# Rebalanced on-chip memory: output-projection weights split evenly between early and late halves, a dedicated staging buffer for the projection phase, moved finish-phase buffers, and page loads issued earlier

A Trainium2 kernel in raw Bass, reviewed for correctness before it was run.

## The reference

~~~python
import numpy as np
import jax
import jax.numpy as jnp
def _softmax(x, axis=-1):
    return jax.nn.softmax(x, axis=axis)
def _gelu(x):
    return jax.nn.gelu(x, approximate=True)
def _silu(x):
    return jax.nn.silu(x)
def _sigmoid(x):
    return jax.nn.sigmoid(x)
def _layernorm(x, axis=-1, eps=1e-05):
    m = jnp.mean(x, axis=axis, keepdims=True)
    v = jnp.var(x, axis=axis, keepdims=True)
    return (x - m) / jnp.sqrt(v + eps)
def _scatter_add(tgt, idx, src, axis=0):
    return tgt.at[idx].add(src)
def _segment_sum(src, seg, n):
    return jax.ops.segment_sum(src, seg, n)
kernel_name = 'mk_cond_resid_d4_seqx_r8_086851'
def setup_inputs(seed: int=0):
    np.random.seed(seed)
    _w = jnp.asarray
    def _rec_inputs():
        import jax
        import jax.numpy as jnp
        _rk = jax.random.key(seed)
        x = -0.0005207 + 1.001 * jax.random.normal(jax.random.fold_in(_rk, 1), (64, 32, 512), jnp.float32)
        _lenS = 32 - jax.random.randint(jax.random.fold_in(_rk, 7), (64,), 0, max(1, 32 // 4) + 1, jnp.int32)
        _lenS2 = 32 - jax.random.randint(jax.random.fold_in(_rk, 8), (64,), 0, max(1, 32 // 4) + 1, jnp.int32)
        itok_Bx16_0_63 = jax.random.randint(jax.random.fold_in(_rk, 11), (64, 16), 0, 64, jnp.int32)
        itok_B_207_1644 = jax.random.randint(jax.random.fold_in(_rk, 12), (64,), 207, 1645, jnp.int32)
        itok_B_0_7 = jax.random.randint(jax.random.fold_in(_rk, 13), (64,), 0, 8, jnp.int32)
        itok_B_0_23 = jax.random.randint(jax.random.fold_in(_rk, 14), (64,), 0, 24, jnp.int32)
        itok_B_4_50 = jax.random.randint(jax.random.fold_in(_rk, 15), (64,), 4, 51, jnp.int32)
        return (x, itok_Bx16_0_63, itok_B_207_1644, itok_B_0_7, itok_B_0_23, itok_B_4_50)
    x, itok_Bx16_0_63, itok_B_207_1644, itok_B_0_7, itok_B_0_23, itok_B_4_50 = _rec_inputs()
    def _L0_cond_setup():
        import jax, jax.numpy as jnp
        import numpy as np
        B, S, HID = (4, 128, 512)
        D, HQ, HK = (128, 32, 8)
        PAGES, PSIZE, NPP = (64, 32, 16)
        THETA = 10000.0
        EPS = 1e-06
        SCALE = 1.0 / float(np.sqrt(D))
        def _rmsnorm(t, w):
            var = jnp.mean(t * t, axis=-1, keepdims=True)
            return t * jax.lax.rsqrt(var + EPS) * w
        def _rope(t, pos):
            inv_freq = 1.0 / THETA ** (jnp.arange(0, D, 2, dtype=jnp.float32) / D)
            freqs = pos[..., None].astype(jnp.float32) * inv_freq
            cos = jnp.cos(freqs)[:, :, None, :]
            sin = jnp.sin(freqs)[:, :, None, :]
            t1, t2 = (t[..., :D // 2], t[..., D // 2:])
            return jnp.concatenate([t1 * cos - t2 * sin, t2 * cos + t1 * sin], axis=-1)
        key = jax.random.key(seed)
        ks = jax.random.split(key, 10)
        x = jax.random.normal(ks[0], (B, S, HID), jnp.float32)
        Wq = jax.random.normal(ks[1], (HQ * D, HID), jnp.float32) * 0.02
        Wk = jax.random.normal(ks[2], (HK * D, HID), jnp.float32) * 0.02
        Wv = jax.random.normal(ks[3], (HK * D, HID), jnp.float32) * 0.02
        Wo = jax.random.normal(ks[4], (HID, HQ * D), jnp.float32) * 0.02
        q_norm_w = jax.random.uniform(ks[5], (D,), jnp.float32)
        k_norm_w = jax.random.uniform(ks[6], (D,), jnp.float32)
        k_cache = jax.random.normal(ks[7], (PAGES, PSIZE, HK, D), jnp.float32)
        v_cache = jax.random.normal(ks[8], (PAGES, PSIZE, HK, D), jnp.float32)
        block_table = jnp.arange(B * NPP, dtype=jnp.int32).reshape(B, NPP)
        cache_seqlens = jax.random.randint(ks[9], (B,), 0, 475).astype(jnp.int32)
        return dict(x=x, Wq=Wq, Wk=Wk, Wv=Wv, Wo=Wo, q_norm_w=q_norm_w, k_norm_w=k_norm_w, k_cache=k_cache, v_cache=v_cache, block_table=block_table, cache_seqlens=cache_seqlens)
    _L0_cond_all = _L0_cond_setup()
    _L0_cond_in = {k: v for k, v in _L0_cond_all.items() if k in ('Wq', 'Wk', 'Wv', 'Wo', 'q_norm_w', 'k_norm_w', 'k_cache', 'v_cache')}
    del _L0_cond_all
    def _L1_cond_setup():
        import jax, jax.numpy as jnp
        import numpy as np
        TOP_K = 2
        LANG_BIAS = 5.0
        SCALING = 32.0 / 16.0
        LANGUAGE_PAD_ID = -1
        key = jax.random.key(seed)
        ks = jax.random.split(key, 6)
        B, T, D, O, E, R = (4, 256, 512, 512, 8, 16)
        x = jax.random.normal(ks[0], (B, T, D), dtype=jnp.float32)
        language_ids = jax.random.randint(ks[1], (B,), 0, E).astype(jnp.int64)
        W = jax.random.normal(ks[2], (O, D), dtype=jnp.float32) * (1.0 / np.sqrt(D))
        Wr = jax.random.normal(ks[3], (E, D), dtype=jnp.float32) * (1.0 / np.sqrt(D))
        A = jax.random.normal(ks[4], (E, R, D), dtype=jnp.float32) * (1.0 / np.sqrt(D))
        Bm = jax.random.normal(ks[5], (O, R), dtype=jnp.float32) * 0.0
        Bm = jnp.broadcast_to(Bm, (E, O, R)) + jax.random.normal(ks[5], (E, O, R), dtype=jnp.float32) * 0.02
        return {'x': x, 'language_ids': language_ids, 'W': W, 'Wr': Wr, 'A': A, 'B': Bm}
    _L1_cond_all = _L1_cond_setup()
    _L1_cond_in = {k: v for k, v in _L1_cond_all.items() if k in ('W', 'Wr', 'A', 'B')}
    del _L1_cond_all
    def _L2_cond_setup():
        import jax, jax.numpy as jnp
        import numpy as np
        R = 16
        ALPHA = 32
        SCALING = ALPHA / R
        SLOTS = 32
        IN_F = 512
        OUT_F = 512
        B, T = (8, 128)
        key = jax.random.key(seed)
        k1, k2, k3, k4, k5, k6 = jax.random.split(key, 6)
        x = jax.random.normal(k1, (B, T, IN_F), dtype=jnp.float32)
        adapter_mapping = jax.random.randint(k2, (B,), 0, SLOTS, dtype=jnp.int32)
        W = jax.random.normal(k3, (OUT_F, IN_F), dtype=jnp.float32) * 0.02
        b = jax.random.normal(k4, (OUT_F,), dtype=jnp.float32) * 0.02
        lora_As = jax.random.normal(k5, (SLOTS, IN_F, R), dtype=jnp.float32) * 0.02
        lora_Bs = jax.random.normal(k6, (SLOTS, R, OUT_F), dtype=jnp.float32) * 0.02
        return {'x': x, 'adapter_mapping': adapter_mapping, 'W': W, 'b': b, 'lora_As': lora_As, 'lora_Bs': lora_Bs}
    _L2_cond_all = _L2_cond_setup()
    _L2_cond_in = {k: v for k, v in _L2_cond_all.items() if k in ('W', 'b', 'lora_As', 'lora_Bs')}
    del _L2_cond_all
    def _L3_cond_setup():
        import jax, jax.numpy as jnp
        import numpy as np
        RANK = 16
        ALPHA = 16.0
        SCALING = ALPHA / RANK
        key = jax.random.key(seed)
        k1, k2, k3, k4 = jax.random.split(key, 4)
        batch, n_tok, d_in, d_out, n_adapters, rank = (8, 256, 512, 512, 64, RANK)
        x = jax.random.normal(k1, (batch, n_tok, d_in), dtype=jnp.float32)
        A = jax.random.normal(k2, (n_adapters, d_out, rank), dtype=jnp.float32) * 0.02
        B = jax.random.normal(k3, (n_adapters, rank, d_in), dtype=jnp.float32)
        adapter_ids = jax.random.randint(k4, (batch,), 0, n_adapters, dtype=jnp.int32)
        return {'x': x, 'A': A, 'B': B, 'adapter_ids': adapter_ids}
    _L3_cond_all = _L3_cond_setup()
    _L3_cond_in = {k: v for k, v in _L3_cond_all.items() if k in ('A', 'B')}
    del _L3_cond_all
    return {'x': x, 'itok_Bx16_0_63': itok_Bx16_0_63, 'itok_B_207_1644': itok_B_207_1644, 'itok_B_0_7': itok_B_0_7, 'itok_B_0_23': itok_B_0_23, 'itok_B_4_50': itok_B_4_50, 'L0_cond_Wq': _L0_cond_in['Wq'], 'L0_cond_Wk': _L0_cond_in['Wk'], 'L0_cond_Wv': _L0_cond_in['Wv'], 'L0_cond_Wo': _L0_cond_in['Wo'], 'L0_cond_q_norm_w': _L0_cond_in['q_norm_w'], 'L0_cond_k_norm_w': _L0_cond_in['k_norm_w'], 'L0_cond_k_cache': _L0_cond_in['k_cache'], 'L0_cond_v_cache': _L0_cond_in['v_cache'], 'L1_cond_W': _L1_cond_in['W'], 'L1_cond_Wr': _L1_cond_in['Wr'], 'L1_cond_A': _L1_cond_in['A'], 'L1_cond_B': _L1_cond_in['B'], 'L2_cond_W': _L2_cond_in['W'], 'L2_cond_b': _L2_cond_in['b'], 'L2_cond_lora_As': _L2_cond_in['lora_As'], 'L2_cond_lora_Bs': _L2_cond_in['lora_Bs'], 'L3_cond_A': _L3_cond_in['A'], 'L3_cond_B': _L3_cond_in['B']}
def reference(x, itok_Bx16_0_63, itok_B_207_1644, itok_B_0_7, itok_B_0_23, itok_B_4_50, L0_cond_Wq, L0_cond_Wk, L0_cond_Wv, L0_cond_Wo, L0_cond_q_norm_w, L0_cond_k_norm_w, L0_cond_k_cache, L0_cond_v_cache, L1_cond_W, L1_cond_Wr, L1_cond_A, L1_cond_B, L2_cond_W, L2_cond_b, L2_cond_lora_As, L2_cond_lora_Bs, L3_cond_A, L3_cond_B):
    import jax
    import jax.numpy as jnp
    def _L0_cond_ref(x, Wq, Wk, Wv, Wo, q_norm_w, k_norm_w, k_cache, v_cache, block_table, cache_seqlens):
        import jax, jax.numpy as jnp
        import numpy as np
        B, S, HID = (4, 128, 512)
        D, HQ, HK = (128, 32, 8)
        PAGES, PSIZE, NPP = (64, 32, 16)
        THETA = 10000.0
        EPS = 1e-06
        SCALE = 1.0 / float(np.sqrt(D))
        def _rmsnorm(t, w):
            var = jnp.mean(t * t, axis=-1, keepdims=True)
            return t * jax.lax.rsqrt(var + EPS) * w
        def _rope(t, pos):
            inv_freq = 1.0 / THETA ** (jnp.arange(0, D, 2, dtype=jnp.float32) / D)
            freqs = pos[..., None].astype(jnp.float32) * inv_freq
            cos = jnp.cos(freqs)[:, :, None, :]
            sin = jnp.sin(freqs)[:, :, None, :]
            t1, t2 = (t[..., :D // 2], t[..., D // 2:])
            return jnp.concatenate([t1 * cos - t2 * sin, t2 * cos + t1 * sin], axis=-1)
        bsz, seqlen, _ = x.shape
        q = jnp.einsum('bsd,ed->bse', x, Wq).reshape(bsz, seqlen, HQ, D)
        k = jnp.einsum('bsd,ed->bse', x, Wk).reshape(bsz, seqlen, HK, D)
        v = jnp.einsum('bsd,ed->bse', x, Wv).reshape(bsz, seqlen, HK, D)
        q = _rmsnorm(q, q_norm_w)
        k = _rmsnorm(k, k_norm_w)
        pos = cache_seqlens[:, None] + jnp.arange(seqlen)[None, :]
        q = _rope(q, pos)
        k = _rope(k, pos)
        L = NPP * PSIZE
        kc = k_cache[block_table].reshape(bsz, L, HK, D)
        vc = v_cache[block_table].reshape(bsz, L, HK, D)
        k_all = jnp.concatenate([kc, k], axis=1)
        v_all = jnp.concatenate([vc, v], axis=1)
        valid_c = jnp.arange(L)[None, :] < cache_seqlens[:, None]
        valid = jnp.concatenate([valid_c, jnp.ones((bsz, seqlen), dtype=bool)], axis=1)
        rep = HQ // HK
        k_all = jnp.repeat(k_all, rep, axis=2)
        v_all = jnp.repeat(v_all, rep, axis=2)
        scores = jnp.einsum('bqhd,bkhd->bhqk', q, k_all) * SCALE
        scores = jnp.where(valid[:, None, None, :], scores, -1e+30)
        probs = jax.nn.softmax(scores, axis=-1)
        o = jnp.einsum('bhqk,bkhd->bqhd', probs, v_all)
        o = o.reshape(bsz, seqlen, HQ * D)
        return jnp.einsum('bse,de->bsd', o, Wo)
    def _L1_cond_ref(x, language_ids, W, Wr, A, B):
        import jax, jax.numpy as jnp
        import numpy as np
        TOP_K = 2
        LANG_BIAS = 5.0
        SCALING = 32.0 / 16.0
        LANGUAGE_PAD_ID = -1
        base = jnp.einsum('btd,od->bto', x, W)
        E = Wr.shape[0]
        logits = jnp.einsum('btd,ed->bte', x.astype(jnp.float32), Wr.astype(jnp.float32))
        expert_targets = language_ids
        valid = expert_targets >= 0
        tgt = jnp.where(valid, expert_targets, 0)
        bias = jax.nn.one_hot(tgt, E, dtype=logits.dtype) * LANG_BIAS
        bias = jnp.where(valid[:, None], bias, 0.0)
        logits = logits + bias[:, None, :]
        topw, topi = jax.lax.top_k(logits, TOP_K)
        weights = jax.nn.softmax(topw, axis=-1)
        gates = jnp.sum(jax.nn.one_hot(topi, E, dtype=weights.dtype) * weights[..., None], axis=-2)
        gates = gates.astype(x.dtype)
        h = jnp.einsum('btd,erd->bter', x, A)
        lora_out = jnp.einsum('bter,bte,eor->bto', h, gates, B)
        return base + SCALING * lora_out
    def _L2_cond_ref(x, adapter_mapping, W, b, lora_As, lora_Bs):
        import jax, jax.numpy as jnp
        import numpy as np
        R = 16
        ALPHA = 32
        SCALING = ALPHA / R
        SLOTS = 32
        IN_F = 512
        OUT_F = 512
        B, T = (8, 128)
        base_out = jnp.einsum('bti,oi->bto', x, W) + b
        A = lora_As[adapter_mapping]
        Bm = lora_Bs[adapter_mapping]
        lora_h = jnp.einsum('bti,bir->btr', x, A)
        lora_out = jnp.einsum('btr,bro->bto', lora_h, Bm)
        return base_out + lora_out * SCALING
    def _L3_cond_ref(x, A, B, adapter_ids):
        import jax, jax.numpy as jnp
        import numpy as np
        RANK = 16
        ALPHA = 16.0
        SCALING = ALPHA / RANK
        B_req = B[adapter_ids]
        A_req = A[adapter_ids]
        Bx = jnp.einsum('bni,bri->bnr', x, B_req)
        out = jnp.einsum('bnr,bor->bno', Bx, A_req)
        return out * SCALING
    x = x + _L0_cond_ref(x, L0_cond_Wq, L0_cond_Wk, L0_cond_Wv, L0_cond_Wo, L0_cond_q_norm_w, L0_cond_k_norm_w, L0_cond_k_cache, L0_cond_v_cache, itok_Bx16_0_63, itok_B_207_1644)
    x = x + _L1_cond_ref(x, itok_B_0_7, L1_cond_W, L1_cond_Wr, L1_cond_A, L1_cond_B)
    x = x + _L2_cond_ref(x, itok_B_0_23, L2_cond_W, L2_cond_b, L2_cond_lora_As, L2_cond_lora_Bs)
    x = x + _L3_cond_ref(x, L3_cond_A, L3_cond_B, itok_B_4_50)
    return x
_drawn_inputs = setup_inputs
def setup_inputs(seed=0):
    import zlib
    import numpy as np
    out = dict(_drawn_inputs(seed))
    spreads = {}
    factors = {'L0_cond_Wk': 8.0,
     'L0_cond_Wv': 8.0,
     'L0_cond_k_norm_w': 8.0,
     'L1_cond_Wr': 6.335,
     'L2_cond_b': 5.453,
     'L0_cond_k_cache': 4.134,
     'L0_cond_v_cache': 3.028}
    for name, (base, spread) in spreads.items():
        noise = np.random.default_rng([zlib.crc32(name.encode()), seed]).standard_normal(out[name].shape)
        drawn = base * np.exp(spread * noise) if base else spread * noise
        out[name] = jnp.asarray(drawn.astype(out[name].dtype))
    for name, factor in factors.items():
        out[name] = (out[name] * factor).astype(out[name].dtype)
    return out
~~~

## The kernel before

This version passed the check below.

Parts that the change does not touch are left out, as marked.

~~~python
from contextlib import ExitStack
import numpy as np
import concourse.bass as bass
from concourse import mybir
from concourse.alu_op_type import AluOpType as ALU
ACT = mybir.ActivationFunctionType
AX = mybir.AxisListType
F32 = mybir.dt.float32
F32R = mybir.dt.float32r
I32 = mybir.dt.int32
U32 = mybir.dt.uint32
P = 128
B, S, D = 64, 32, 512
DC = D // P
TOK = B * S
TB = P // S
NT = TOK // P
HQ, HK, HD = 32, 8, 128
REP = HQ // HK
NPP, PSIZE, PAGES = 16, 32, 64
L = NPP * PSIZE
KEYS = L + S
KC = L // P
ROWS = REP * S
QUARTER = 4
SLICE = 512
NQ, NK, NV = HQ * HD // SLICE, HK * HD // SLICE, HK * HD // SLICE
NSL = NQ + NK + NV
HS = SLICE // HD
SLOTS = NPP + 1
BUFS = 3
VALUES = HK * PSIZE
PAGE = VALUES + 2 * HD
O_BYTES = 2 * HK * ROWS * 4
WO_EARLY = 24
HI_EARLY = 8
SPLIT_FROM = 9
HALF = HD // 2
SCALE = float(HD) ** -0.5
RMS_EPS = 1e-6
NEG = -1e30
E, R1 = 8, 16
LANG_BIAS = 5.0
MOE_SCALING = 2.0
R2, LORA_SCALING = 16, 2.0
R3 = 16
ER = E * R1
LOWS = TB * R2
CH = 8
NCH = HQ // CH
TWO_PI = 6.283185307179586
TWO_PI_HI, TWO_PI_LO = 6.28125, 0.0019353071795864769
ROUND = 12582912.0
PI_IN = 3.1415925
def at_least(engine, sem, value):
    if not (isinstance(value, int) and value <= 0):
        engine.wait_ge(sem, value)
def buf_of(b):
    return (b + BUFS - 1) % BUFS
def o_start(nc):
    return (nc.sbuf_usable_end - O_BYTES) // 32 * 32
def hi_start(nc):
    return o_start(nc) - HI_EARLY * D * 4
def decoder(nc, x_t, x_rows, w_qkv, wo_t, q_norm_w, k_norm_w, inv_freq, kv_pages, block_table, seqlens,
            lang, slot2, slot3, w1_t, wr_a_t, b1_rows, w2_t, bias2, a2_rows, b2_rows, b3_rows, a3_rows, out):
    with ExitStack() as whole:
        def sem(name):
            return whole.enter_context(nc.semaphore(name))
        ident = whole.enter_context(nc.sbuf_tensor("ident", [P, P], F32))
        wo_start = nc.sbuf_base
        wo_early = whole.enter_context(nc.sbuf_tensor("wo_early", [P, WO_EARLY, D], F32))
        lo_early = nc.alloc_sbuf_tensor_at("lo_early", [P, WO_EARLY, D], F32R, offset=wo_start)
        hi_early = nc.alloc_sbuf_tensor_at("hi_early", [P, HI_EARLY, D], F32R, offset=hi_start(nc))
        wo_in = sem("wo_in")
        hi_early_done, early_split = sem("hi_early_done"), sem("early_split")
        o_stored = [sem("o_stored0"), sem("o_stored1")]
        q_dram = nc.dram_tensor("q_spill", (B, HD, HQ * S), F32, kind="Internal").ap()
        k_dram = nc.dram_tensor("k_spill", (B, HD, HK * S), F32, kind="Internal").ap()
        v_dram = nc.dram_tensor("v_spill", (TOK, HK * HD), F32, kind="Internal").ap()
        o_dram = nc.dram_tensor("o_spill", (B, HD, HQ * S), F32, kind="Internal").ap()
        with nc.Block() as block, ExitStack() as ctx:
            def sb(name, shape, dt=F32):
                return ctx.enter_context(nc.sbuf_tensor(name, shape, dt))
            q_start = nc.sbuf_base
            q_t = sb("q_t", [P, 2, HK, ROWS])
            kv_start = nc.sbuf_base
            kv = sb("kv", [P, BUFS, SLOTS, PAGE])
            BUF_BYTES = SLOTS * PAGE * 4
            seq_f = sb("seq_f", [P, B])
            pages = sb("pages", [P, B * NPP], I32)
            in_page_i = sb("in_page_i", [P, 1], I32)
            key_index = sb("key_index", [P, L])
            tables = (seq_f, pages, in_page_i, key_index)
            pages_in = [sem(f"pages_in{i}") for i in range(BUFS)]
            q_in = [sem("q_in0"), sem("q_in1")]
            def load_pages(sp, b):
                _, page = nc.values_load_multi_w_load_instructions(
                    pages[0:1, b * NPP:(b + 1) * NPP], engines=[mybir.EngineType.SP], min_val=0,
                    max_val=PAGES - 1, skip_runtime_bounds_check_because="the table names pages of the cache")
                for i in range(NPP):
                    sp.dma_start(kv[:, buf_of(b), i],
                                 kv_pages[bass.ds(page[i], 1)].rearrange("b d n -> (b d) n")).then_inc(pages_in[buf_of(b)], 16)
            def load_own_keys(sp, b):
                sp.dma_start(kv[:, buf_of(b), NPP, 0:VALUES], k_dram[b]).then_inc(pages_in[buf_of(b)], 16)
            def load_queries(sp, b):
                sp.dma_start(q_t[:, b % 2].rearrange("p g n -> p (g n)"), q_dram[b]).then_inc(q_in[b % 2], 16)
            raw = nc.alloc_sbuf_tensor_at("raw", [P, 2, TB * CH * S], F32, offset=q_start)
            place = [kv_start]
            def after(name, shape, halves=""):
                at, n = place[0], int(np.prod(shape[1:])) * 4
                place[0] = at + n
                whole_one = nc.alloc_sbuf_tensor_at(name, shape, F32, offset=at)
                return (whole_one, nc.alloc_sbuf_tensor_at(halves, shape, F32R, offset=at)) if halves else whole_one
            wo_late, lo_late = after("wo_late", [P, HQ - WO_EARLY, D], "lo_late")
            o_hi_done, o_split = sem("o_hi_done"), sem("o_split")
            o_hi = nc.alloc_sbuf_tensor_at("o_hi", [P, 2, CH, P], F32R, offset=place[0])
            place[0] += 2 * CH * P * 4
            wr_a = after("wr_a", [P, DC, E + ER])
            b1, b1_lo = after("b1", [ER, D], "b1_lo")
            bias = after("bias", [P, D])
            x1 = after("x1", [P, D])
            down2 = after("down2", [P, TB, DC, R2])
            assert place[0] <= kv_start + BUF_BYTES
            place = [kv_start + BUF_BYTES]
            w1, w1_lo = after("w1", [P, DC, D], "w1_lo")
            o_lo = nc.alloc_sbuf_tensor_at("o_lo", [P, 2, CH, P], F32R, offset=place[0])
            place[0] += 2 * CH * P * 4
            up2, up2_lo = after("up2", [2 * LOWS, D], "up2_lo")
            assert place[0] <= kv_start + 2 * BUF_BYTES
            early_bytes = place[0] - q_start
            raw_in = [sem(f"raw_in{i}") for i in range(NCH)]
            x_rows_in, w_small_in = sem("x_rows_in"), sem("w_small_in")
            def load_chunk(sp, t, c):
                src = o_dram[bass.ds(t * TB, TB), :, c * CH * S:(c + 1) * CH * S]
                sp.dma_start(raw[:, c % 2].rearrange("p (b n) -> p b n", b=TB), src.rearrange("b d n -> d b n"))\
                    .then_inc(raw_in[c], 16)
            def split_upper(act, t, c):
                act.wait_ge(raw_in[c], 16 * t + 16)
                nc.scalar.activation(o_hi[:, c % 2].rearrange("p h (b s) -> p b h s", s=S),
                                     raw[:, c % 2].rearrange("p (b h s) -> p b h s", b=TB, s=S), ACT.Copy)\
                    .then_inc(o_hi_done, 1)
            def split_lower(dve, t, c):
                dve.wait_ge(o_hi_done, t * NCH + c + 1)
                nc.vector.tensor_tensor(o_lo[:, c % 2].rearrange("p h (b s) -> p b h s", s=S),
                                        raw[:, c % 2].rearrange("p (b h s) -> p b h s", b=TB, s=S),
                                        o_hi[:, c % 2].bitcast(F32).rearrange("p h (b s) -> p b h s", s=S),
                                        ALU.subtract).then_inc(o_split, 1)
            def load_x(sp, t):
                sp.dma_start(x1[:, :], x_rows[bass.ds(t * P, P), :]).then_inc(x_rows_in, 16)
            def load_first(sp):
                load_x(sp, 0)
                sp.dma_start(wr_a[:, :, :], wr_a_t).then_inc(w_small_in, 16)
                sp.dma_start(b1[:, :], b1_rows).then_inc(w_small_in, 16)
            def load_late(sp):
                sp.dma_start(wo_late[:, :, :], wo_t[:, WO_EARLY:HQ, :]).then_inc(wo_in, 16)
            def load_weights(sp, w2):
                sp.dma_start(w1[:, :, :], w1_t).then_inc(w_small_in, 16)
                sp.dma_start(w2[:, :, :], w2_t).then_inc(w_small_in, 16)
                sp.dma_start(bias[:, :], bias2.partition_broadcast(P)).then_inc(w_small_in, 16)
            stored = [sem("stored0"), sem("stored1")]
            loads = (load_pages, load_own_keys, load_queries)
            projected, copied = project(nc, block, sem, ident, *tables, q_t, kv, kv_start, wo_early, wo_start, stored, loads, x_t, w_qkv, q_norm_w, k_norm_w,
                    inv_freq, block_table, seqlens, q_dram, k_dram, v_dram)
            summed, o_out = attend(nc, block, sem, projected, copied, *tables, q_t, kv, pages_in, q_in, wo_early, wo_in, lo_early, hi_early,
                   hi_early_done, early_split, stored, o_stored, loads, load_chunk, load_first, load_late, split_upper, split_lower, wo_t,
                   v_dram, o_dram)
            ctx.close()
            buffers = (raw, wo_late, lo_late, w1, w1_lo, o_hi, o_lo, o_split, wr_a, b1, b1_lo, bias, x1, up2, up2_lo, down2)
            finish(nc, block, sem, summed, o_out, ident, wo_early, wo_in, lo_early, hi_early, early_split, o_stored, buffers, q_start, early_bytes,
                   raw_in, x_rows_in, w_small_in, load_chunk, load_x, load_weights, split_upper, split_lower, lang, slot2, slot3, a2_rows, b2_rows, b3_rows, a3_rows, out)
def project(nc, block, sem, ident, seq_f, pages, in_page_i, key_index, q_t, kv, kv_start, wo_early, wo_start, stored, loads,
            x_t, w_qkv, q_norm_w, k_norm_w, inv_freq, block_table, seqlens, q_dram, k_dram, v_dram):
    MM_BANKS = 6
    ORDER = [NQ + NK, *range(NQ + NK), *range(NQ + NK + 1, NSL)]
    KIND = ["q" if i < NQ else "k" if i < NQ + NK else "v" for i in ORDER]
    TILES = NSL * NT
    GROUPS = NT // QUARTER
    QKS = (NQ + NK) * NT
    assert KIND[0] == KIND[-1] == "v" and "v" not in KIND[1:-1]
    with ExitStack() as ctx:
        def sb(name, shape, dt=F32):
            return ctx.enter_context(nc.sbuf_tensor(name, shape, dt))
        def part(buffer, start, shape, dt=F32):
            names = " ".join(f"d{i}" for i in range(len(shape) - 1))
            sizes = {f"d{i}": n for i, n in enumerate(shape[1:])}
            n = int(np.prod(shape[1:]))
            ap = buffer[:, start:start + n]
            ap = ap if dt == F32 else ap.bitcast(dt)
            return ap.rearrange(f"p ({names}) -> p {names}", **sizes)
        TRIG = NT * HALF
        of_first, of_second = (kv[:, buf_of(b)].rearrange("p s n -> p (s n)") for b in range(2))
        wo_flat = wo_early[:, :, :].rearrange("p h n -> p (h n)")
        X_RAW = 2 * DC * QUARTER * P
        x_raw = part(of_first, 0, [P, 2, DC, QUARTER * P])
        freq = part(of_first, X_RAW, [P, HALF])
        seq_i = part(of_first, X_RAW + HALF, [P, B], I32)
        pos = part(of_first, X_RAW + HALF + B, [P, NT])
        in_page = part(of_first, X_RAW + HALF + B + NT, [P, 1])
        smalls = X_RAW + HALF + B + NT + 1
        eps = part(of_first, smalls, [P, 1])
        sumsq, rms, rstd = (part(of_first, smalls + 1 + i * 2 * HS, [P, 2, HS]) for i in range(3))
        norm_q = part(of_first, smalls + 1 + 6 * HS, [P, HD])
        norm_k = part(of_first, smalls + 1 + 6 * HS + HD, [P, HD])
        w_raw = part(of_first, smalls + 1 + 6 * HS + 2 * HD, [P, 2, DC, SLICE])
        tabs = [part(of_second, i * NT * HD, [P, NT, HD]) for i in range(4)]
        straight, crossed = {"q": tabs[0], "k": tabs[1]}, {"q": tabs[2], "k": tabs[3]}
        part_c = part(q_t[:, 0].rearrange("p g n -> p (g n)"), 0, [P, 2, HS, HD])
        roped = part(q_t[:, 1].rearrange("p g n -> p (g n)"), 0, [P, 2, HS, HD])
        x_hi = nc.alloc_sbuf_tensor_at("x_hi", [P, DC, TOK], F32R, offset=kv_start + buf_of(2) * SLOTS * PAGE * 4)
        x_lo = nc.alloc_sbuf_tensor_at("x_lo", [P, DC, TOK], F32R, offset=wo_start)
        stage = part(wo_flat, DC * TOK, [P, 2, QUARTER * SLICE])
        w_hi = sb("w_hi", [P, 2, DC, SLICE], F32R)
        w_lo = sb("w_lo", [P, 2, DC, SLICE], F32R)
        minus_norm = sb("minus_norm", [P, 2, HALF])
        squares = sb("squares", [P, 2, HS, HD])
        normed = sb("normed", [P, 2, HS, HD])
        part_s = sb("part_s", [P, 2, HS, HD])
        angle, turns = (buf[:, :, :, :].rearrange("p i h d -> p (i h d)").rearrange("p (t n) -> p t n", n=HALF)
                        for buf in (squares, normed))
        reduced = part(q_t[:, 0].rearrange("p g n -> p (g n)"), 0, [P, NT, HALF])
        key_i = part(q_t[:, 1].rearrange("p g n -> p (g n)"), 0, [P, L], I32)
        cos, sin = straight["k"][:, :, HALF:HD], crossed["k"][:, :, HALF:HD]
        acc = [ctx.enter_context(nc.psum_tensor(f"acc{i}", [P, SLICE], F32)) for i in range(MM_BANKS)]
        load_pages, load_own_keys, load_queries = loads
        PIECES = [(0, 1), (1, 2)] + [(t, t + 2) for t in range(2, NT, 2)]
        X_DONE = [sum(hi <= QUARTER * (q + 1) for _, hi in PIECES) for q in range(NT // QUARTER)]
        LATE = {1: 4, 3: 5, 5: 6, 7: 7, 9: 8}
        SINES_AT = (8, 10)
        def piece(k):
            lo, hi = PIECES[k]
            q = lo // QUARTER
            return slice(lo * P, hi * P), q, slice((lo - q * QUARTER) * P, (hi - q * QUARTER) * P)
        angles_in, consts_in = sem("angles_in"), sem("consts_in")
        x_first = sem("x_first")
        w_first = [sem(f"w_first{c}") for c in range(DC)]
        x_in = [sem("x_in0"), sem("x_in1")]
        w_in = [sem("w_in0"), sem("w_in1")]
        iota_done = sem("iota_done")
        ident_done = sem("ident_done")
        table_step = sem("table_step")
        angles_done = sem("angles_done")
        trig_done = sem("trig_done")
        minus_done = sem("minus_done")
        straight_q_done, crossed_q_done = sem("straight_q_done"), sem("crossed_q_done")
        tables_k = sem("tables_k")
# ... lines 246 to 268 left out
        def group_of(n):
            return n // QUARTER
        def stage_of(n):
            t = n % QUARTER
            return stage[:, group_of(n) % 2, t * SLICE:(t + 1) * SLICE]
        def stored_before(g):
            return 16 * sum(1 if KIND[i // GROUPS] == "v" else QUARTER * TB for i in range(g % 2, g, 2))
        def w_landed(engine, s):
            engine.wait_ge(w_in[s % 2], 16 * (s // 2 + s % 2))
# ... lines 278 to 285 left out
        def _(sp):
            half = QUARTER * P // 2
            sp.dma_start(x_raw[:, 0, :, 0:half], x_t[0][:, :, 0:half]).then_inc(x_first, 16)
            for c in range(DC):
# ... lines 290 to 297 left out
            sp.dma_start(pages[0:1, :], block_table.rearrange("(o n) -> o n", o=1)).then_inc(consts_in, 16)
            for q in range(2, NT // QUARTER):
                sp.wait_ge(x_split, X_DONE[q - 2])
                sp.dma_start(x_raw[:, q % 2], x_t[q]).then_inc(x_in[q % 2], 16)
            def first_pages(b):
                if b == 0:
# ... lines 304 to 306 left out
                    sp.wait_ge(tables_k, 4)
                    split_wait(sp, NSL - 1)
                load_pages(sp, b)
            def first_projected(b):
                if b == 0:
                    for i in range(2):
                        sp.wait_ge(stored[i], stored_before((NSL - 1) * GROUPS + i))
                load_own_keys(sp, b)
                load_queries(sp, b)
            def follow_weights(s):
                if s + 2 < NSL:
                    split_wait(sp, s)
                    sp.dma_start(w_raw[:, s % 2], w_qkv[ORDER[s + 2]]).then_inc(w_in[s % 2], 16)
            def store(s, g):
                buf, i = stage[:, g % 2], ORDER[s]
                last = (s * GROUPS + g + 1) * QUARTER
                if KIND[s] == "v":
                    sp.wait_ge(staged_v, v_before(last))
                    at = (i - NQ - NK) * SLICE
                    dst = v_dram[g * QUARTER * P:(g + 1) * QUARTER * P, at:at + SLICE]
                    sp.dma_start(dst.rearrange("(t p) n -> p t n", p=P),
                                 buf.rearrange("p (t n) -> p t n", n=SLICE)).then_inc(stored[g % 2], 16)
                else:
                    to, at = (q_dram, i * HS * S) if KIND[s] == "q" else (k_dram, (i - NQ) * HS * S)
                    for t in range(QUARTER):
                        sp.wait_ge(staged_qk, qk_before(last - QUARTER + t + 1))
                        for a in range(TB):
                            dst = to[(g * QUARTER + t) * TB + a, :, at:at + HS * S].rearrange("(c e) n -> e c n", e=S)
                            src = buf[a * S:(a + 1) * S, t * SLICE:(t + 1) * SLICE].rearrange("p (c n) -> p c n", n=HS * S)
                            sp.dma_start(dst, src).then_inc(stored[g % 2], 16)
            for s in range(NSL):
                follow_weights(s)
                for g in range(GROUPS):
                    store(s, g)
                    if s == NSL - 1:
                        if g in (1, 2):
                            first_projected(g - 1)
# ... lines 344 to 346 left out
        def _(pool):
# ... lines 348 to 391 left out
            for k in range(4):
                key_table(k)
            for s in range(2, NSL):
                for c in range(DC):
                    at_least(pool, mm_done, NT * (s - 1) + 3 * c)
                    split(s, c)
        @block.scalar
        def _(act):
# ... lines 400 to 409 left out
            def wait_stage(n):
                if n % QUARTER == 0:
                    g = group_of(n)
                    at_least(act, stored[g % 2], stored_before(g))
# ... lines 414 to 462 left out
        def _(dve):
# ... lines 464 to 546 left out
            def turn(n):
                m, i = qk_before(n), n % 2
                dve.wait_ge(roped_done, m + 1)
                if n % QUARTER == 0:
                    at_least(dve, stored[group_of(n) % 2], stored_before(group_of(n)))
                nc.vector.transpose(stage_of(n).rearrange("p (c h s) -> p h c s", h=HS, s=S),
# ... lines 553 to 599 left out
def attend(nc, block, sem, projected, copied, seq_f, pages, in_page_i, key_index, q_t, kv, pages_in, q_in, wo_early,
           wo_in, lo_early, hi_early, hi_early_done, early_split, stored, o_stored, loads, load_chunk, load_first, load_late, split_upper,
           split_lower, wo_t, v_dram, o_dram):
    UNITS = B * HK
    PERIODS = UNITS // 2
    BANK = 512
    CUT = 9
    QUAD = P // S
    SLOTS_P = 4
    SUM_LAG = 3
    with ExitStack() as ctx:
        def sb(name, shape, dt=F32):
            return ctx.enter_context(nc.sbuf_tensor(name, shape, dt))
        def ps(name, shape):
            return ctx.enter_context(nc.psum_tensor(name, shape, F32))
        mask = sb("mask", [P, 2, KEYS])
        probs = sb("probs", [P, SLOTS_P, KEYS])
        neg_max = sb("neg_max", [P, SLOTS_P])
        row_sum = sb("row_sum", [P, SLOTS_P])
        inv_sum = sb("inv_sum", [P, SLOTS_P])
        p_t = sb("p_t", [P, 2, SLOTS, REP, S])
        assert nc.sbuf_base <= hi_start(nc)
        o_t = nc.alloc_sbuf_tensor_at("o_t", [P, 2, HK, ROWS], F32, offset=o_start(nc))
        s_banks = [ps(f"s_bank{i}", [P, 2 * BANK]) for i in range(2)]
        o_banks = [ps(f"o_bank{a}", [P, BANK]) for a in range(QUAD)]
        load_pages, load_own_keys, load_queries = loads
        v_own_in = [sem(f"v_own_in{i}") for i in range(BUFS)]
        own_unmasked = sem("own_unmasked")
        scored = sem("scored")
        masked_in = sem("mask_built")
        masked = sem("masked")
        weighed = sem("weighed")
        inverted = sem("inverted")
        normed = sem("weights_normed")
        turned = sem("weights_turned")
        summed = sem("values_summed")
        o_out = sem("o_out")
        WO_WITH = {b: HS * (b - 2) for b in range(2, 2 + WO_EARLY // HS)}
        def s_run(n):
            return s_banks[n % 2][:, BANK - CUT * PSIZE:BANK - CUT * PSIZE + KEYS]
        @block.sync
        def _(sp):
            def load_v_own(b):
                for a in range(QUAD):
                    sp.dma_start(kv[a * S:(a + 1) * S, buf_of(b), NPP, VALUES:PAGE],
                                 v_dram[b * S:(b + 1) * S, a * 2 * HD:(a + 1) * 2 * HD]).then_inc(v_own_in[buf_of(b)], 16)
            def store(b):
                sp.wait_ge(o_out, (b + 1) * QUAD)
                sp.dma_start(o_dram[b], o_t[:, b % 2].rearrange("p g n -> p (g n)")).then_inc(o_stored[b % 2], 16)
            for i in range(2):
                sp.wait_ge(stored[i], 16 * (NV + (NQ + NK) * NT) * (NT // QUARTER) // 2)
            sp.wait_ge(projected, NSL * NT)
            for b in range(B):
                if b >= BUFS:
                    sp.wait_ge(summed, 4 * (b - BUFS + 1))
                if b >= 2:
                    load_pages(sp, b)
                    load_own_keys(sp, b)
                load_v_own(b)
                if b >= 2:
                    sp.wait_ge(scored, (b - 1) * HK)
                    load_queries(sp, b)
                if b in WO_WITH:
                    h = WO_WITH[b]
                    sp.dma_start(wo_early[:, h:h + HS], wo_t[:, h:h + HS, :]).then_inc(wo_in, 16)
                if b >= BUFS:
                    store(b - BUFS)
            sp.wait_ge(summed, 4 * (B - 2))
            load_late(sp)
            store(B - 3)
            sp.wait_ge(summed, 4 * (B - 1))
            store(B - 2)
            sp.wait_ge(scored, UNITS)
            for par in range(2):
                sp.wait_ge(o_stored[par], 16 * TB // 2)
            for c in range(2):
                load_chunk(sp, 0, c)
            load_first(sp)
            store(B - 1)
        @block.gpsimd
        def _(pool):
            pool.wait_ge(projected, NSL * NT)
            def upper_weights(h):
                if h == 0:
                    pool.wait_ge(wo_in, 16 * (WO_EARLY // HS))
                nc.gpsimd.tensor_copy(hi_early[:, h], wo_early[:, h]).then_inc(hi_early_done, 1)
            def lower_weights(h):
                pool.wait_ge(hi_early_done, h + 1)
                nc.gpsimd.tensor_sub(lo_early[:, h], wo_early[:, h], hi_early[:, h].bitcast(F32)).then_inc(early_split, 1)
            for h in range(HI_EARLY):
                pool.wait_ge(normed, (SPLIT_FROM + h) * HK + 2)
                upper_weights(h)
# ... lines 692 to 725 left out
        def _(dve):
# ... lines 727 to 742 left out
            def turn(n):
# ... lines 744 to 747 left out
                nc.vector.transpose(p_t[:, m % 2, :, r], probs[:, n % SLOTS_P].rearrange("p (c e) -> p c e", e=S))\
                    .then_inc(turned, 1)
            dve.wait_ge(projected, NSL * NT)
            nc.vector.memset(mask[:, :, L:KEYS], 0.0).then_inc(own_unmasked, 1)
            dve.wait_ge(own_unmasked, 1)
# ... lines 753 to 815 left out
def finish(nc, block, sem, summed, o_out, ident, wo_early, wo_in, lo_early, hi_early, early_split, o_stored, buffers, early_start, early_bytes,
           raw_in, x_rows_in, w_small_in, load_chunk, load_x, load_weights, split_upper, split_lower, lang, slot2, slot3, a2_rows, b2_rows, b3_rows, a3_rows, out):
    GATE_STEPS = 10
    assert R2 == R3
    with ExitStack() as ctx:
        def sb(name, shape, dt=F32):
            return ctx.enter_context(nc.sbuf_tensor(name, shape, dt))
        def ps(name, shape):
            return ctx.enter_context(nc.psum_tensor(name, shape, F32))
        raw, wo_late, lo_late, w1, w1_lo, o_hi, o_lo, o_split, wr_a, b1, b1_lo, bias, x1, up2, up2_lo, down2 = buffers
        assert nc.sbuf_base == early_start
        sb("early_buffers", [P, early_bytes // 4])
        hi_late = sb("hi_late", [P, HQ - HI_EARLY, D], F32R)
        w2_at = nc.sbuf_base
        w2 = sb("w2", [P, DC, D])
# ... lines 831 to 859 left out
        top = sb("top", [P, E])
        top_i = sb("top_i", [P, E], U32)
        top_f = sb("top_f", [P, E])
        gap = sb("gap", [P, 1])
        ratio = sb("ratio", [P, 1])
        denom = sb("denom", [P, 1])
        gate = sb("gate", [P, 2])
        gates1 = sb("gates1", [P, E])
        gates = sb("gates", [P, E])
        assert nc.sbuf_base <= hi_start(nc)
        projs = [ps("proj0", [P, D]), None]
        turn = ps("turn", [P, D])
        wide = ps("wide", [P, D])
        slim = ps("slim", [P, D])
        projs[1] = ps("proj1", [P, D])
        slots_in, lang_in = sem("slots_in"), sem("lang_in")
        own_set, expert_set, lang_set = sem("own_set"), sem("expert_set"), sem("lang_set")
        wo_hi_done, wo_split, wo_split_pool = sem("wo_hi_done"), sem("wo_split"), sem("wo_split_pool")
        chunk_done = sem("chunk_done")
        x1_done, x2_done, x2b_done, x3_done, x4_done = (sem(f"x{i}_done") for i in ("1", "2", "2b", "3", "4"))
        x_turned, xt_out = sem("x_turned"), sem("xt_out")
        slim_done, low_done, low_turned, low_out = sem("slim_done"), sem("low_done"), sem("low_turned"), sem("low_out")
        wide_done = sem("wide_done")
        w_hi_done, w_lo_done = sem("fixed_hi_done"), sem("fixed_lo_done")
        up_hi_done, up_split = [sem("up2_hi_done"), sem("up3_hi_done")], [sem("up2_split"), sem("up3_split")]
        low_step = sem("low_step")
        xt_hi_done, xt_lo_done = sem("xt_hi_done"), sem("xt_lo_done")
        gate_step, gap_done, ratio_done, gates_done = sem("gate_step"), sem("gap_done"), sem("ratio_done"), sem("gates_done")
        down_in, up_in = [sem("down2_in"), sem("down3_in")], [sem("up2_in"), sem("up3_in")]
        out_stored = sem("out_stored")
        LAYERS = 3
        WO_PIECE = 2
        FIRST_PIECE = HI_EARLY // WO_PIECE
        PIECES = range(FIRST_PIECE, HQ // WO_PIECE)
        POOL_PIECES = (FIRST_PIECE + 2, FIRST_PIECE + 5, FIRST_PIECE + 8)
        CHUNK_AFTER = {FIRST_PIECE + 5: 2, FIRST_PIECE + 9: 3}
        def of_heads(early, late, h0, h1):
            return early[:, h0:h1] if h1 <= WO_EARLY else late[:, h0 - WO_EARLY:h1 - WO_EARLY]
        def low_width(layer):
            return (ER, LOWS, LOWS)[layer]
        def wo_raw(k):
            return of_heads(wo_early, wo_late, k * WO_PIECE, (k + 1) * WO_PIECE)
        def wo_lower(k):
            h0, h1 = k * WO_PIECE, (k + 1) * WO_PIECE
            return of_heads(lo_early, lo_late, h0, h1), wo_raw(k), hi_late[:, h0 - HI_EARLY:h1 - HI_EARLY].bitcast(F32)
        def split_before(pieces, k):
            return sum(i <= k for i in pieces)
        DVE_PIECES = [k for k in PIECES if k not in POOL_PIECES]
        @block.sync
        def _(sp):
            def follow_chunk(t, c):
                at_least(sp, o_split, t * NCH + c - 1)
                load_chunk(sp, t, c)
            def gather(t, i, wait):
                rows_d, rows_u = (a2_rows, b3_rows)[i], (b2_rows, a3_rows)[i]
                down, up = (down2, down3)[i], ups[i][0]
                _, slot = nc.values_load_multi_w_load_instructions(
                    slots[0:1, bass.ds(t, 1), i].rearrange("o t a -> o (t a)"), engines=[mybir.EngineType.SP],
                    min_val=0, max_val=rows_d.shape[0] - 1, skip_runtime_bounds_check_because="slots name adapters")
                if wait:
                    sp.wait_ge(wide_done, (t - 1) * LAYERS + 2 + i)
                for a in range(TB):
                    sp.dma_start(down[:, a].rearrange("p c r -> p (c r)"),
                                 rows_d[bass.ds(slot[a], 1)].rearrange("s p n -> (s p) n")).then_inc(down_in[i], 16)
                    for first in (0, LOWS):
                        sp.dma_start(up[first + R2 * a:first + R2 * (a + 1), :],
                                     rows_u[bass.ds(slot[a], 1)].rearrange("s r n -> (s r) n")).then_inc(up_in[i], 16)
            def store(t):
                sp.wait_ge(x4_done, t + 1)
                sp.dma_start(out[bass.ds(t * P, P), :], x[:, :]).then_inc(out_stored, 16)
# ... lines 930 to 963 left out
        def _(pool):
# ... lines 965 to 972 left out
            pool.wait_ge(own_set, 2 + 2 * TB)
            for k in POOL_PIECES:
                pool.wait_ge(wo_hi_done, k - FIRST_PIECE + 1)
                if k == PIECES[-1]:
                    pool.wait_ge(o_split, NCH)
# ... lines 978 to 1000 left out
        def _(act):
# ... lines 1002 to 1018 left out
            def chain(t, ahead, beyond):
# ... lines 1020 to 1035 left out
                if beyond:
                    upper(t + 2, 1)
            act.wait_ge(wo_in, 16 * (WO_EARLY // HS))
            for k in PIECES:
                if k * WO_PIECE == WO_EARLY:
                    act.wait_ge(wo_in, 16 * (WO_EARLY // HS + 1))
                h0 = k * WO_PIECE - HI_EARLY
                nc.scalar.activation(hi_late[:, h0:h0 + WO_PIECE], wo_raw(k), ACT.Copy).then_inc(wo_hi_done, 1)
                if k in CHUNK_AFTER:
                    upper(0, CHUNK_AFTER[k])
            act.wait_ge(w_small_in, 16 * 5)
            for par in range(2):
# ... lines 1048 to 1058 left out
        def _(dve):
# ... lines 1060 to 1075 left out
            def chain(t, par, before, ahead, beyond):
# ... lines 1077 to 1084 left out
                dve.wait_ge(x_rows_in, t * 16 + 16)
                nc.vector.tensor_tensor(x1[:, :], projs[par][:, :], x1[:, :], ALU.add).then_inc(x1_done, 1)
                if before:
                    result(t - 1)
# ... lines 1089 to 1105 left out
                link(nc.vector.tensor_scalar(gates[:, :], expert[:, :], top_f[:, 1:2], gate[:, 1:2], ALU.is_equal, ALU.mult))
                assert links[0] == GATE_STEPS
                nc.vector.tensor_tensor(gates[:, :], gates[:, :], gates1[:, :], ALU.add).then_inc(gates_done, 1)
                dve.wait_ge(gates_done, t + 1)
# ... lines 1110 to 1116 left out
                at_least(dve, out_stored, t * 16)
                nc.vector.tensor_tensor(x[:, :], wide[:, :], x1[:, :], ALU.add).then_inc(x2_done, 1)
                lower_x(t, 1)
                dve.wait_ge(slim_done, t * LAYERS + 2)
# ... lines 1121 to 1134 left out
            for k in PIECES:
                if k in DVE_PIECES:
                    dve.wait_ge(wo_hi_done, k - FIRST_PIECE + 1)
                    low_half, whole_piece, high_half = wo_lower(k)
                    nc.vector.tensor_tensor(low_half, whole_piece, high_half, ALU.subtract).then_inc(wo_split, 1)
                if k in CHUNK_AFTER:
                    lower(0, CHUNK_AFTER[k])
            dve.wait_ge(expert_set, 1)
            dve.wait_ge(lang_in, 16)
# ... lines 1144 to 1157 left out
        HEAD_START = 4
        @block.tensor
        def _(pe):
            def heads(t, par, h0, h1):
                for h in range(h0, h1):
# ... lines 1163 to 1165 left out
                    if isinstance(t, int) and t == 0:
                        if h == 0:
                            pe.wait_ge(early_split, HI_EARLY)
                        elif h >= HI_EARLY and h % WO_PIECE == 0:
                            k = h // WO_PIECE
                            if k in POOL_PIECES:
                                pe.wait_ge(wo_split_pool, split_before(POOL_PIECES, k))
                            else:
                                pe.wait_ge(wo_split, split_before(DVE_PIECES, k))
                    i = h % CH
                    upper = hi_early[:, h] if h < HI_EARLY else hi_late[:, h - HI_EARLY]
                    lower = of_heads(lo_early, lo_late, h, h + 1)[:, 0]
                    pe.matmul(projs[par][:, :], o_hi[:, c % 2, i], upper, start=h == 0, stop=False)
# ... lines 1179 to 1182 left out
            def chain(t, par, ahead, beyond):
                at = [HEAD_START]
                def fill(n):
# ... lines 1186 to 1190 left out
                    at[0] += n
                for layer, (residual, done) in enumerate(((x1, x1_done), (x, x2_done), (x, x3_done))):
                    pe.wait_ge(done, t + 1)
                    for c in range(DC):
# ... lines 1195 to 1240 left out
                    fill((2, 2, 0)[layer])
                assert at[0] == HQ + HEAD_START
            heads(0, 0, 0, HQ)
            pe.wait_ge(o_out, B * TB)
# ... lines 1245 to 1253 left out
def kernel(**inputs):
# ... lines 1255 to 1258 left out
    def chunked(w):
        return w.T.reshape(DC, P, -1).transpose(1, 0, 2)
    x = a["x"].reshape(TOK, D)
    w = np.concatenate([a["L0_cond_Wq"], a["L0_cond_Wk"], a["L0_cond_Wv"]])
    exponent = np.arange(0, HD, 2, dtype=np.float32) / np.float32(HD)
    arrays = {
        "x_t": chunked(x).reshape(P, DC, 4, TOK // 4).transpose(2, 0, 1, 3),
        "x_rows": x,
        "w_qkv": chunked(w).reshape(P, DC, NSL, SLICE).transpose(2, 0, 1, 3),
        "wo_t": a["L0_cond_Wo"].T.reshape(HQ, HD, D).transpose(1, 0, 2),
        "q_norm_w": a["L0_cond_q_norm_w"],
# ... lines 1270 to 1291 left out
    args = [nc.dram_tensor(f"in_{k}", v.shape, mybir.dt.from_np(v.dtype), kind="ExternalInput").ap()
            for k, v in arrays.items()]
    out = nc.dram_tensor("out_x", (TOK, D), F32, kind="ExternalOutput").ap()
# ... lines 1295 to 1298 left out
~~~

## The change

The change prepares sixteen heads of the output weights while attention runs, instead of eight, so the final phase has half the table left to split and the pool engine is released from that job. `wo_early` shrinks to 32 KiB, which `x_lo` fills exactly, and the projection's `stage` becomes a tensor of its own. The finish-phase buffers are rearranged over the first two `kv` buffers so that the longer `wo_late` fits. The page loads of batch 2 are issued as soon as the last projection matmul is done, without waiting for the projection results to reach DRAM.

~~~diff
--- before.py
+++ after.py
@@ -31,10 +31,10 @@
 BUFS = 3
 VALUES = HK * PSIZE
 PAGE = VALUES + 2 * HD
 O_BYTES = 2 * HK * ROWS * 4
-WO_EARLY = 24
-HI_EARLY = 8
+WO_EARLY = 16
+HI_EARLY = 16
 SPLIT_FROM = 9
 HALF = HD // 2
 SCALE = float(HD) ** -0.5
 RMS_EPS = 1e-6
@@ -111,18 +111,18 @@
                 place[0] = at + n
                 whole_one = nc.alloc_sbuf_tensor_at(name, shape, F32, offset=at)
                 return (whole_one, nc.alloc_sbuf_tensor_at(halves, shape, F32R, offset=at)) if halves else whole_one
             wo_late, lo_late = after("wo_late", [P, HQ - WO_EARLY, D], "lo_late")
+            x1 = after("x1", [P, D])
+            assert place[0] <= kv_start + BUF_BYTES
             o_hi_done, o_split = sem("o_hi_done"), sem("o_split")
+            place = [kv_start + BUF_BYTES]
             o_hi = nc.alloc_sbuf_tensor_at("o_hi", [P, 2, CH, P], F32R, offset=place[0])
             place[0] += 2 * CH * P * 4
             wr_a = after("wr_a", [P, DC, E + ER])
             b1, b1_lo = after("b1", [ER, D], "b1_lo")
             bias = after("bias", [P, D])
-            x1 = after("x1", [P, D])
             down2 = after("down2", [P, TB, DC, R2])
-            assert place[0] <= kv_start + BUF_BYTES
-            place = [kv_start + BUF_BYTES]
             w1, w1_lo = after("w1", [P, DC, D], "w1_lo")
             o_lo = nc.alloc_sbuf_tensor_at("o_lo", [P, 2, CH, P], F32R, offset=place[0])
             place[0] += 2 * CH * P * 4
             up2, up2_lo = after("up2", [2 * LOWS, D], "up2_lo")
@@ -188,9 +188,8 @@
             ap = ap if dt == F32 else ap.bitcast(dt)
             return ap.rearrange(f"p ({names}) -> p {names}", **sizes)
         TRIG = NT * HALF
         of_first, of_second = (kv[:, buf_of(b)].rearrange("p s n -> p (s n)") for b in range(2))
-        wo_flat = wo_early[:, :, :].rearrange("p h n -> p (h n)")
         X_RAW = 2 * DC * QUARTER * P
         x_raw = part(of_first, 0, [P, 2, DC, QUARTER * P])
         freq = part(of_first, X_RAW, [P, HALF])
         seq_i = part(of_first, X_RAW + HALF, [P, B], I32)
@@ -207,9 +206,9 @@
         part_c = part(q_t[:, 0].rearrange("p g n -> p (g n)"), 0, [P, 2, HS, HD])
         roped = part(q_t[:, 1].rearrange("p g n -> p (g n)"), 0, [P, 2, HS, HD])
         x_hi = nc.alloc_sbuf_tensor_at("x_hi", [P, DC, TOK], F32R, offset=kv_start + buf_of(2) * SLOTS * PAGE * 4)
         x_lo = nc.alloc_sbuf_tensor_at("x_lo", [P, DC, TOK], F32R, offset=wo_start)
-        stage = part(wo_flat, DC * TOK, [P, 2, QUARTER * SLICE])
+        stage = sb("stage", [P, 2, QUARTER * SLICE])
         w_hi = sb("w_hi", [P, 2, DC, SLICE], F32R)
         w_lo = sb("w_lo", [P, 2, DC, SLICE], F32R)
         minus_norm = sb("minus_norm", [P, 2, HALF])
         squares = sb("squares", [P, 2, HS, HD])
@@ -645,16 +644,18 @@
                                  v_dram[b * S:(b + 1) * S, a * 2 * HD:(a + 1) * 2 * HD]).then_inc(v_own_in[buf_of(b)], 16)
             def store(b):
                 sp.wait_ge(o_out, (b + 1) * QUAD)
                 sp.dma_start(o_dram[b], o_t[:, b % 2].rearrange("p g n -> p (g n)")).then_inc(o_stored[b % 2], 16)
+            sp.wait_ge(projected, NSL * NT)
+            load_pages(sp, 2)
             for i in range(2):
                 sp.wait_ge(stored[i], 16 * (NV + (NQ + NK) * NT) * (NT // QUARTER) // 2)
-            sp.wait_ge(projected, NSL * NT)
             for b in range(B):
                 if b >= BUFS:
                     sp.wait_ge(summed, 4 * (b - BUFS + 1))
+                if b > 2:
+                    load_pages(sp, b)
                 if b >= 2:
-                    load_pages(sp, b)
                     load_own_keys(sp, b)
                 load_v_own(b)
                 if b >= 2:
                     sp.wait_ge(scored, (b - 1) * HK)
@@ -890,10 +891,10 @@
         LAYERS = 3
         WO_PIECE = 2
         FIRST_PIECE = HI_EARLY // WO_PIECE
         PIECES = range(FIRST_PIECE, HQ // WO_PIECE)
-        POOL_PIECES = (FIRST_PIECE + 2, FIRST_PIECE + 5, FIRST_PIECE + 8)
-        CHUNK_AFTER = {FIRST_PIECE + 5: 2, FIRST_PIECE + 9: 3}
+        POOL_PIECES = ()
+        CHUNK_AFTER = {FIRST_PIECE + 1: 2, FIRST_PIECE + 5: 3}
         def of_heads(early, late, h0, h1):
             return early[:, h0:h1] if h1 <= WO_EARLY else late[:, h0 - WO_EARLY:h1 - WO_EARLY]
         def low_width(layer):
             return (ER, LOWS, LOWS)[layer]
~~~

## The check

The check is the build for the chip, then a run in the instruction-level simulator with its race detector on. The run must end, and the outputs must be finite and agree with the reference within bounds. The ways it can end:

A. it passes
B. a data race: two accesses to the same memory (SBUF, PSUM or DRAM) that nothing orders, a PSUM bank conflict among them
C. a semaphore race: a wait that different increments can meet, or an increment or clear that is not ordered with a wait and can change what the wait sees
D. deadlock or hang: instructions wait on each other for ever, whether the build finds the cycle, the simulator stops, or the run times out
E. NaN or inf turns up in an output or on the way
F. wrong values: finite, but they differ from the reference by more than the check allows
G. a read of memory that was never written or still holds another tile's data, or an access out of bounds
H. the build refuses the kernel: no space, an operand or instruction that the hardware rules do not allow, or a check of the builder such as low-precision accumulation
I. the chip stops the program with an error

## The review, before the run

**Space.**
- `wo_early` loses 16384 bytes per partition and `stage` costs 2·2048·4 = 16384, so the projection phase peaks where it did.
- `x_lo` is 4·2048·4 = 32768 bytes, exactly the new `wo_early`.
- `hi_early` grows by 16384, so `hi_start` drops by the amount that the attention base drops. That assert is neutral.
- Buffer 0 holds `wo_late` 32768 + `x1` 2048 = 34816 = `BUF_BYTES`, an exact fit.
- Buffer 1 holds 8192 + 2176 + 2048 + 2048 + 1024 + 8192 + 8192 + 2048 = 33920, which fits.
- The finish base falls by 17280 against 16384 for `hi_start`, so its assert holds.

**Moved finish buffers.** `o_hi`, `wr_a`, `b1`, `bias` and `down2` now sit in buffer 1, which batch 62 uses last. SP passes `sp.wait_ge(summed, 4 * (B - 1))` before it issues `load_chunk` and `load_first`. `split_upper` waits for `raw_in`, so `o_hi` is covered too. `wo_late` and `x1` are in buffer 0 (batch 61), behind `4 * (B - 2)`. `hi_late` now starts 896 bytes before buffer 2. The old piece loop already wrote buffer 2 with no wait for it inside the loop, so the guard must precede the loop.

**Counts.** `wo_in` gets four loads at b = 2..5 plus `load_late`, 80 in all. ACT waits for 64, then for 80 at k = 8. Pool's last early wait is `normed` ≥ 24·8+6 = 198 of 512. With `POOL_PIECES` empty, PE takes the `wo_split` branch for k = 8..15. Chunks 0 and 1 use only early heads, so the chunk waits after pieces 9 and 13 cannot close a cycle.

**Early page load.** `load_pages(sp, 2)` overwrites buffer 1, where `x_hi` lives. `x_hi` is last read by the matmuls, and `projected` covers those. The own keys still wait for `stored`.

**Least trusted: the new home of `stage`.** It is the first `sb` allocation in `project`. When that stack closes, `attend` allocates from the same base: `mask` at bytes 0–4352, `probs` at 4352–13056, and `p_t` from about 13152. `stage` covers bytes 0–16384.

Before the change these three lay only over `w_hi` and `w_lo`. Their last reader is PE, so waiting for `projected` was enough. The old `stage` lay in `wo_early`, which is overwritten only after SP's `stored` waits.

Now the last reader of those bytes is a DMA. `store(11, 2)` reads all of `stage[:, 0]` and `store(11, 3)` reads all of `stage[:, 1]`. Their completions raise `stored`, and the only visible wait for the final values is SP's, in `attend`.

DVE runs `dve.wait_ge(projected, NSL * NT)` and then `nc.vector.memset(mask[:, :, L:KEYS], 0.0)`. That writes bytes 2048–2176 and 4224–4352, which are tiles 1 and 2 of group 2 of the last V slice. `projected` appears to be the matmul count, `mm_done`. Even if it counted staged tiles, it would not say that the store had read them. With six banks, the last matmul implies only that tile 185 was copied, so the copy of tile 186 into those bytes may be unordered as well.

`probs` is worse in time. The keys and queries of batches 0 and 1 are loaded during the last slice, so scoring can begin while `store(11, 3)` is still moving 1 MiB. Slot 1 of `probs` ends at byte 8704, inside `stage[:, 1]`. Scores need neither `v_own_in` nor the final values of `stored`, so no indirect edge to the last stores appears there.

The Trainium skill's page "DMA: Bandwidth & Descriptors" makes the completion semaphore the ordering available against a DMA. Neither DVE nor any engine it depends on at the memset is shown waiting for it. The detector should report DMA reads of `stage` against writes of `mask` or `probs`. An omitted `stored` wait on the compute engines would save it, but the old layout needed none.

**Numerics.** The split is the same arithmetic on other engines, so nothing there should move.

Chances: A 7, B 86, C 1, D 1, E 0.5, F 2, G 1, H 1, I 0.5.

Forecast: B

## The result

The version failed with a data race.

~~~text
RaceCondition: Single-core race (core 0)
WRITE(mask) without proper synchronization with prior op READ(stage) that updates stored0 to 5184, but this WRITE only waited on stored0 >= 5168. The prior op is SDMA packets on HWDGE queue of SP (qSPDynamicHW) engines 0,1,2,3,4,5,6,7,8,9,10,11,12,13,14,15 (#705 on engine 0).
Prior Instruction I-1156 :  SP DMACopy wait:S[staged_v]>=28 out=[dt.float32@v_spill_set+1049088:[[1024, 128], [131072, 4], [1, 512]]] in=[dt.float32@stage_set:[[4096, 128], [512, 4], [1, 512]]] queue=qSPDynamicHW mode=Copy oob_is_err=True cce_op=AluOpType.bypass single_packet=False ant_dge_precooked=True  update:S[stored0]+=16
Current Instruction I-19236 : DVE Memset wait:S[mm_done]>=192 out=[dt.float32@mask_set+512:[[1088, 128], [544, 2], [1, 32]]] mode=Const constant=0  update:S[own_unmasked]++1
~~~

## The repair

A later version passed the same check. Against the failing version:

~~~diff
--- before.py
+++ after.py
@@ -201,25 +201,25 @@
         norm_q = part(of_first, smalls + 1 + 6 * HS, [P, HD])
         norm_k = part(of_first, smalls + 1 + 6 * HS + HD, [P, HD])
         w_raw = part(of_first, smalls + 1 + 6 * HS + 2 * HD, [P, 2, DC, SLICE])
         tabs = [part(of_second, i * NT * HD, [P, NT, HD]) for i in range(4)]
         straight, crossed = {"q": tabs[0], "k": tabs[1]}, {"q": tabs[2], "k": tabs[3]}
         part_c = part(q_t[:, 0].rearrange("p g n -> p (g n)"), 0, [P, 2, HS, HD])
         roped = part(q_t[:, 1].rearrange("p g n -> p (g n)"), 0, [P, 2, HS, HD])
         x_hi = nc.alloc_sbuf_tensor_at("x_hi", [P, DC, TOK], F32R, offset=kv_start + buf_of(2) * SLOTS * PAGE * 4)
         x_lo = nc.alloc_sbuf_tensor_at("x_lo", [P, DC, TOK], F32R, offset=wo_start)
-        stage = sb("stage", [P, 2, QUARTER * SLICE])
         w_hi = sb("w_hi", [P, 2, DC, SLICE], F32R)
         w_lo = sb("w_lo", [P, 2, DC, SLICE], F32R)
         minus_norm = sb("minus_norm", [P, 2, HALF])
         squares = sb("squares", [P, 2, HS, HD])
         normed = sb("normed", [P, 2, HS, HD])
         part_s = sb("part_s", [P, 2, HS, HD])
+        stage = sb("stage", [P, 2, QUARTER * SLICE])
         angle, turns = (buf[:, :, :, :].rearrange("p i h d -> p (i h d)").rearrange("p (t n) -> p t n", n=HALF)
                         for buf in (squares, normed))
         reduced = part(q_t[:, 0].rearrange("p g n -> p (g n)"), 0, [P, NT, HALF])
         key_i = part(q_t[:, 1].rearrange("p g n -> p (g n)"), 0, [P, L], I32)
         cos, sin = straight["k"][:, :, HALF:HD], crossed["k"][:, :, HALF:HD]
         acc = [ctx.enter_context(nc.psum_tensor(f"acc{i}", [P, SLICE], F32)) for i in range(MM_BANKS)]
         load_pages, load_own_keys, load_queries = loads
         PIECES = [(0, 1), (1, 2)] + [(t, t + 2) for t in range(2, NT, 2)]
         X_DONE = [sum(hi <= QUARTER * (q + 1) for _, hi in PIECES) for q in range(NT // QUARTER)]
~~~

## Which parts matter

Each of these was run through the same check:

- only the part of the repair at lines 217 to 217 (from `angle, turns = (buf[:, :, :, :].rearrange("p i h d -> p (i h d)").rear`) of the failing version: was refused by the build ("ValueError: Tensor name 'stage' already used (TensorDebugInfo(tensor_name='stage', format='NHC', shape=VecI64([128, 2, 2048]))) /   line 1297, in kernel: decoder(nc, *args, out) /   line 162, in decoder: projected, copied = project(nc, block, sem, ident, *tables, q_t, kv, kv_start, wo_early, wo_start, stored, loads, x_t, w_qkv, q_norm_w, k_norm_w,")

## Why

The fault is the new home of `stage`. The line `stage = sb("stage", [P, 2, QUARTER * SLICE])` makes it the first stack allocation of `project`. When that stack closes, `attend` allocates `mask`, `probs` and `p_t` from the same base. `stage` covers bytes 0–16384 from there and `mask` covers bytes 0–4352.

The prior access in the message can be placed exactly. Its DRAM offset 1049088 is 1024·1024 + 512, which is row 1024 and column 512 of `v_spill`. That makes g = 2 and the second V slice, so it is `store(11, 2)`. Its wait `staged_v>=28` is the 16 tiles of the first V slice plus 12 of the last. It reads all of `stage[:, 0]`, bytes 0–8192.

Its completion raises `stored0` to 16·162·4/2 = 5184, the value that SP waits for in `attend`.

The current access is `nc.vector.memset(mask[:, :, L:KEYS], 0.0)`, behind `dve.wait_ge(projected, NSL * NT)`. The message prints that wait as `mm_done>=192`. The memset writes bytes 2048–2176 and 4224–4352, inside `stage[:, 0]`.

The 5168 in the message is `stored_before(46)`: 16·(2 + 20·16 + 1). That is the wait taken before group 46 is staged, so that its half of `stage` is free. It most likely reaches DVE through PE: the last matmul reuses one of six banks, so it comes after tile 185 has left PSUM. The lines with PE's wait for a free bank are left out. 5168 covers `store(11, 0)`, one store short of the read at issue.

Before the change this could not happen. The old `stage` was the last 16384 bytes of `wo_early`. Those bytes were next written by weight loads that SP issues after its `stored` waits. `mask` and `probs` lay only over `w_hi` and `w_lo`, for which the matmul count was enough.

The repair moves the `stage` line behind `part_s`. `w_hi` and `w_lo` (32768 bytes), `minus_norm` (512) and three buffers of 4096 now precede it, so `stage` covers bytes 45568–61952. `attend`'s own allocations end near 30560.

The later owner of the new bytes is also ordered. The assert `nc.sbuf_base <= hi_start(nc)` puts `o_t` at or above about byte 63300, so within `attend` the new `stage` can meet only `hi_early` or unused space. Pool first writes `hi_early` after `pool.wait_ge(wo_in, 16 * (WO_EARLY // HS))`. SP issues those loads after waiting for all of `stored`.

So the repair cures the fault by placement: the next writer already waits for the stores. It adds no wait and silences nothing.

Removing the old line and adding the new one belong together. The addition alone was refused because the name 'stage' was already used, so that run says nothing about the race. Removing the line alone was not run.

Everything else in the change stands in the version that passed: the early `load_pages(sp, 2)`, the moved finish buffers, the 16/16 head split and the empty `POOL_PIECES`. With `stage` moved, none of it fails the check.

The detector names one pair only. Whether `probs` or `p_t` would also have raced with the last stores, or the `mask` memset with the staging of tile 186, is not shown. Adding `stored` waits to the engines of `attend`, with `stage` left first, was not run.

## On a chip

It could do harm: if the memset lands before the DMA has read those bytes, zeros go to `v_spill` in place of projected values, and later attention uses them. This rests on the code, where the memset's own wait is for `mm_done`, and on the Trainium skill's page "DMA: Bandwidth & Descriptors", which gives the completion semaphore as the ordering available against a DMA. No chip run is shown.

## The review in hindsight

The review gave the right letter, and the failing pair is one of the two it named (`mask` or `probs` against `stage`). The deciding step was to ask who reads the bytes under `mask` last, before and after the change: "Now the last reader of those bytes is a DMA." From there it noted that the only visible wait for the final `stored` values is SP's, while DVE passes on `projected` and then writes `mask`.

It worked the overlap out in bytes (2048–2176 and 4224–4352), and the message's `mask_set+512` with a step of 544 elements gives the same bytes. Its reading that `projected` "appears to be the matmul count, `mm_done`" is confirmed by the printed wait. The bank argument, that the last matmul implies only tile 185 was copied, fits the 5168 in the message.

Its remarks on `probs` and on the copy of tile 186 go beyond the one pair reported. They are neither confirmed nor refuted. No real flaw in the path to the verdict shows.

## What to carry to other kernels

When a buffer moves to another address, find which tensor of the next phase gets the same bytes, and check that its writers are ordered after the buffer's last readers and writers. If such a reader is a DMA, a matmul count does not by itself cover it. By the Trainium skill's DMA page the ordering to look for is the completion semaphore at its full count, so check that the new owner depends on its final value, not on one a store earlier. Allocation order within a phase decides this overlap, so putting the buffer where the next writer already waits can be the whole repair, as it was here.
